# A change to a kernel

A Trainium2 kernel in raw Bass. Each change is traced through the code before it is run; then its result is given, and at the end why.

## The inputs

From the reference program:

~~~python
kernel_name = 'mk_xattn_ffn_d1_seqx_r4_db7af0'
~~~

The reference program's inputs, by name, type and shape:

~~~text
x: float32 [8, 256, 256]
ctx_1024: float32 [8, 77, 256]
itok_BxS_0_1023: int32 [8, 256]
itok_BxS2_0_2047: int32 [8, 77]
L0_xattn_q1_w: float32 [256, 256]
L0_xattn_q2_w: float32 [256, 256]
L0_xattn_kv1_w: float32 [512, 256]
L0_xattn_kv2_w: float32 [512, 256]
L0_xattn_proj_w: float32 [256, 256]
L0_xattn_proj_b: float32 [256]
L0_xattn_norm_w: float32 [256]
L0_xattn_lambda_1: float32 [1, 16, 1, 1]
L0_xattn_lambda_2: float32 [1, 16, 1, 1]
L0_ffn_gate_w: float32 [8, 256]
L0_ffn_gate_up_proj: float32 [8, 2048, 256]
L0_ffn_down_proj: float32 [8, 256, 1024]
~~~

## The kernel

This version passes the check below. Parts that the changes do not touch are left out, as marked.

~~~python
from contextlib import ExitStack
import numpy as np
import concourse.bass as bass
from concourse import mybir
F32 = mybir.dt.float32
BF16 = mybir.dt.bfloat16
F16 = mybir.dt.float16
I32 = mybir.dt.int32
U32 = mybir.dt.uint32
ALU = mybir.AluOpType
ACT = mybir.ActivationFunctionType
AX = mybir.AxisListType
P = 128
B, S, D = 8, 256, 256
SK = 77
H, HD = 16, 16
E, FF = 8, 1024
T = B * S
TT = T // P
TPB = S // P
KC = D // P
FC = FF // P
CAP = 512
SUB = CAP // P
NS = (2 * T + E * (CAP - 1)) // CAP
NTP = NS * SUB
CANDS = (288, 304, 320, 352, 384, 448, CAP)
NM = (T - 1) // CANDS[0]
SCALE = HD ** -0.5
VW = HD + 1
W1N, W2N = KC * 2 * FF, FC * D
EW = 2 * (W1N + W2N)
CH = 1024
NCH = (W1N + W2N) // CH
EARLY = 4
STG = 2
# ... lines 37 to 47 stand in the diff
    ctx = ExitStack()
    with ctx:
        def sb(name, shape, dt):
            return ctx.enter_context(nc.sbuf_tensor(name, shape, dt))
        def sem(name):
            return ctx.enter_context(nc.semaphore(name))
        WE = sb("WE", [P, E, EW], BF16)
        FB = sb("FB", [P, 26624 // 2], BF16)
        identf = sb("identf", [P, P], F32)
        ident = identf[:, :].bitcast(BF16).rearrange("p (n two) -> p n two", two=2)[:, :, 1]
        slot_tok = sb("slot_tok", [P, NTP], I32)
        slot_w = sb("slot_w", [P, NTP], F32)
        slot_at = sb("slot_at", [1, 2 * NS], I32)
        def carver(flat, limit):
            at = [0]
            def take(n, dt=F32, parts=P):
                size = n * (2 if dt in (BF16, F16) else 4) // 2
                size += size % 2
                v = flat[0:parts, at[0]:at[0] + size]
                at[0] += size
                assert at[0] <= limit, (at[0], limit)
# ... lines 69 to 71 left out
        tail = late[:, 3 * EW:4 * EW]
        big = carver(late, 3 * EW)
        att = carver(FB[:, :], 3072)
        setup = carver(tail, EW)
        qst = [big(H * S, BF16).rearrange("p (h q) -> p h q", h=H) for _ in range(2)]
        kst = [big(H * 2 * SK, BF16).rearrange("p (h n) -> p h n", h=H) for _ in range(2)]
# ... lines 78 to 100 left out
        sumsq = big(TPB)
        rc = big(2 * H).rearrange("p (a h) -> p a h", a=2)
        lams = big(3 * H).rearrange("p (a h) -> p a h", a=3)
        normw = big(KC)
        negh = big(2)
        xn = att(TPB * D).rearrange("p (t n) -> p t n", t=TPB)
        xnT = att(KC * S).rearrange("p (k n) -> p k n", k=KC)
        qh = att(4 * S, BF16).rearrange("p (m n) -> p m n", m=4)
        wk_sb = setup(KC * 2 * D).rearrange("p (k n) -> p k n", k=KC)
        wv_sb = setup(KC * D).rearrange("p (k n) -> p k n", k=KC)
        ctx_sb = setup(KC * B * SK).rearrange("p (k n) -> p k n", k=KC)
        kh = setup(4 * B * SK, BF16).rearrange("p (m n) -> p m n", m=4)
        kl = setup(4 * B * SK, BF16).rearrange("p (m n) -> p m n", m=4)
# ... lines 114 to 120 stand in the diff
        r_before, r_ones = after(P, BF16), after(P, BF16)
# ... lines 122 to 128 stand in the diff
        tables = carver(FB[:, 1024:7168], 6144)
        oneh = tables(2 * TT * P, F16).rearrange("p (g n j) -> p g n j", n=P, j=JL)
        here = tables(2 * TT * NTP, F16).rearrange("p (g n j) -> p g n j", n=NTP, j=JL)
# ... lines 132 to 158 stand in the diff
        hid = [ffb(CAP) for _ in range(2)]
        hT = [ffb(2 * CAP, BF16).rearrange("p (s n) -> p s n", s=2) for _ in range(3)]
        yT = ffb(KC * CAP).rearrange("p (k n) -> p k n", k=KC)
        y_sb = [ffb(D) for _ in range(2)]
        spare = carver(FB[:, 7680:13312], 5632)
# ... lines 164 to 170 stand in the diff
        A5, A6, A7 = bank[5], bank[6], bank[7]
        up_bank, turn_bank = [bank[0:2], bank[2:4]], bank[7]
        first_bank = bank[6], bank[7], bank[5], bank[0]
        def turned_bank(n):
            return turn_bank if n < 2 * NS - 1 else bank[0]
        def y_bank(s, kc):
            return bank[4 + (KC * s + kc) % 3]
        QROWS = 3 * HD + 2
        qd = [nc.dram_tensor(f"q_parts{p}", [2, QROWS, H, S], BF16, kind="Internal").ap() for p in range(2)]
        kd = nc.dram_tensor("k_parts", [2, 3 * HD, H, B * SK], BF16, kind="Internal").ap()
        xs = nc.dram_tensor("x_parts", [T + SUB * P, 2 * D], BF16, kind="Internal").ap()
        wd = nc.dram_tensor("w_parts", [P, 2 * W2N], BF16, kind="Internal").ap()
        const_ready = sem("const_ready")
# ... lines 184 to 226 left out
        rms_ready = sem("rms_ready")
        otr_mm = sem("otr_mm")
        oT_ready = sem("oT_ready")
        pj_mm = sem("pj_mm")
        xd_in = sem("xd_in")
        xm1_ready = sem("xm1_ready")
        xm_ready = sem("xm_ready")
        ln2_stats = sem("ln2_stats")
        ln2_var = sem("ln2_var")
        ln2_rstd = sem("ln2_rstd")
        x2_ready = sem("x2_ready")
        x2h_ready = sem("x2h_ready")
        x2l_ready = sem("x2l_ready")
# ... lines 240 to 245 stand in the diff
        route_d = sem("route_d")
        route_a = sem("route_a")
        route_m = sem("route_m")
# ... lines 249 to 254 stand in the diff
        slots_ready = sem("slots_ready")
        rconst_ready = sem("rconst_ready")
        xgt_mm = sem("xgt_mm")
        xgT_by_act = sem("xgT_by_act")
        xgT_by_dve = sem("xgT_by_dve")
        xg_turned = [sem(f"xg_turned{p}") for p in range(2)]
        g_mm = sem("g_mm")
        sil_ready = sem("sil_ready")
        h_ready = sem("h_ready")
        hi_ready = sem("hi_ready")
        lo_ready = sem("lo_ready")
        d_mm = sem("d_mm")
# ... lines 267 to 269 left out
        dve_step = sem("dve_step")
# ... lines 271 to 288 left out
        PE_PLAN = (
            ("DT", 0, -1), ("S", 2, 0), ("SC", 2, 1), ("S", 3, 0), ("X2", 0, -2), ("SC", 3, 1), ("S", 4, 0), ("S", 5, 0), ("PV", 0, 0),
            ("OT", 0, -1), ("S", 6, 0), ("S", 7, 0), ("SC", 4, 1), ("SC", 5, 1), ("DT", 1, -1), ("PJ", 0, -1), ("SC", 6, 1), ("S", 8, 0),
            ("S", 9, 0), ("SC", 7, 1), ("PV", 1, 0), ("XT", 0, 3), ("LG", 0, -2), ("SC", 8, 1), ("SC", 9, 1), ("X2", 1, -2), ("S", 10, 0),
            ("S", 11, 0), ("SC", 10, 1), ("Q", 0, 3), ("SC", 11, 1), ("OT", 1, -1), ("S", 12, 0), ("PV", 2, 0), ("S", 13, 0), ("PJ", 1, -1),
            ("MT", 0, 1), ("S", 14, 0), ("S", 15, 0), ("LG", 1, -2), ("Q", 1, 3), ("PV", 3, 0), ("SC", 0, 2), ("S", 0, 1), ("S", 1, 1), ("SC", 1, 2))
# ... lines 295 to 314 left out
        PE_END = (("X2", Z), ("DT", Z + 2), ("DT", Z + 3), ("X2", Z + 1), ("LG", Z), ("OT", Z + 2), ("PJ", Z + 2), ("OT", Z + 3), ("LG", Z + 1),
                  ("PJ", Z + 3), ("X2", Z + 2), ("X2", Z + 3), ("LG", Z + 2), ("LG", Z + 3))
# ... lines 317 to 320 left out
        END_BANK = {("X2", Z + 1): 0, ("LG", Z): 1, ("PJ", Z + 3): 0, ("LG", Z + 1): 4, ("OT", Z + 3): 6, ("X2", Z + 2): 5, ("LG", Z + 2): 2,
                    ("X2", Z + 3): 6, ("LG", Z + 3): 1}
        def bank_no(kind, n):
            return END_BANK.get((kind, n), {"OT": 5, "PJ": 7, "X2": 7, "LG": 5}[kind])
# ... lines 325 to 348 left out
        def parts(n):
            _, o, apart = piece(ATT[n])
# ... lines 351 to 354 left out
        def late_parts(j):
            n, at = LATE[j]
            _, o, apart = piece(n)
            return [WE[:, n // NCH, x + at:x + at + CH // 2] for x in (o, o + apart)]
# ... lines 359 to 365 left out
        def _(sp):
# ... lines 367 to 395 left out
            def load_late(j):
                n, at = LATE[j]
# ... lines 398 to 405 left out
                sp.dma_start(late_stage[j % LSTG], piece(n)[0][:, at:at + CH // 2]).then_inc(late_in[j % LSTG], 16)
# ... lines 407 to 512 left out
            def park_in():
                sp.wait_ge(split_out, 64)
                sp.wait_ge(late_lo, len(LATE) - NU)
                sp.dma_start(WE[:, E - 1, 2 * W1N:EW], wd).then_inc(parked_in, 16)
# ... lines 517 to 519 left out
            for s in range(NS - 1):
# ... lines 521 to 529 left out
        def _(pool):
            pool_count = [0]
            def step(ins, n=pool_count):
                ins.then_inc(pool_step, 1)
                n[0] += 1
                pool.wait_ge(pool_step, n[0])
            step(nc.gpsimd.memset(identf[:, :], 0.0))
            nc.gpsimd.affine_select(out=identf[:, :], in_=identf[:, :], compare_op=ALU.not_equal, fill=1.0, base=0,
                                    pattern=[[-1, P]], channel_multiplier=1).then_inc(const_ready, 1)
            step(nc.gpsimd.memset(negh, -0.5))
            def lo_part(n, quarter):
                hi, lo = parts(n)
                c = slice(quarter * CH // 4, (quarter + 1) * CH // 4)
                pool.wait_ge(w_hi, n + 1)
                nc.gpsimd.tensor_tensor(lo[:, c], stage[n % STG][:, c], hi[:, c], ALU.subtract).then_inc(w_lo, 1)
# ... lines 545 to 556 stand in the diff
                nc.gpsimd.memset(r_one8, 1.0).then_inc(rconst_ready, 1)
                step(nc.gpsimd.memset(r_reset.rearrange("p e t -> p (e t)"), 1.0))
                nc.gpsimd.memset(r_reset[:, :, 0:1], 0.0).then_inc(rconst_ready, 1)
            def add_epsilon(w, t, src, src_sem, k, mul, eps, done):
                pool.wait_ge(src_sem, k + 1)
                nc.gpsimd.tensor_scalar(veps[:, w, t:t + 1], src, mul, eps, ALU.mult, ALU.add).then_inc(done, 1)
            def inverse_root(w, t, src_sem, k, done):
                pool.wait_ge(src_sem, k + 1)
                nc.gpsimd.tensor_tensor(rstd[:, w, t:t + 1], veps[:, w, t:t + 1], negh[:, 0:1], ALU.pow).then_inc(done, 1)
            def ln1(b):
                for t in range(TPB):
                    add_epsilon(0, t, mv[:, 0, t, 1:2], ln1_stats, TPB * b + t, 1.0, 1e-5, ln1_var)
                    inverse_root(0, t, ln1_var, TPB * b + t, ln1_rstd)
# ... lines 570 to 581 left out
            routing_constants()
            for kind, i, b in steps(POOL_PLAN):
                if kind == "RS":
                    add_epsilon(0, i, mv[:, 0, i, 1:2], ln1_stats, TPB * b + i, 1.0, 1e-5, ln1_var)
                    inverse_root(0, i, ln1_var, TPB * b + i, ln1_rstd)
                if kind == "RM":
                    add_epsilon(2, i, sumsq[:, i:i + 1], ss_ready, TPB * b + i, 1.0 / D, 1e-6, rms_var)
                    inverse_root(2, i, rms_var, TPB * b + i, rms_ready)
                if kind == "R2":
                    add_epsilon(1, i, mv[:, 1, i, 1:2], ln2_stats, TPB * b + i, 1.0, 1e-5, ln2_var)
                    inverse_root(1, i, ln2_var, TPB * b + i, ln2_rstd)
                if kind == "L" and piece_of(b, i // 4) is not None:
                    lo_part(piece_of(b, i // 4), i % 4)
# ... lines 595 to 600 stand in the diff
                    pool.wait_ge(xgt_mm, c - 3)
                if c >= 6:
                    pool.wait_ge(xg_turned[c % 2], 16 * (c // 2 - 2))
                pool.indirect_dma_start(out=gathered(c), out_offset=None, in_=xs,
                                        in_offset=bass.IndirectOffsetOnAxis(ap=slot_tok[:, c:c + 1].bitcast(U32), axis=0),
                                        ).then_inc((xg_first if 2 <= c < 4 else xg_in)[c % 2], 16)
            def scatter(c):
                pool.wait_ge(y_ready, c + 1)
                if c >= SUB and c % SUB == 0:
                    for p in range(2):
                        pool.wait_ge(y_out[p], 8 * c)
                pool.indirect_dma_start(out=out, out_offset=bass.IndirectOffsetOnAxis(ap=slot_tok[:, c:c + 1].bitcast(U32), axis=0),
                                        in_=result_tile(c), in_offset=None, compute_op=ALU.add).then_inc(y_out[c % 2], 16)
            for c in range(SUB + 2):
                gather(c)
            for s in range(NS):
                if s + 1 < NS:
# ... lines 618 to 622 left out
                if s + 2 < NS:
# ... lines 624 to 628 left out
            for i in range(SUB):
                scatter(SUB * (NS - 1) + i)
            for p in range(2):
                pool.wait_ge(y_out[p], 8 * NTP)
        @block.scalar
        def _(act):
# ... lines 635 to 671 left out
            def oT_copy(n):
# ... lines 673 to 675 left out
                nc.scalar.activation(oT, bank[bank_no("OT", n)][:, 0:KC * P], ACT.Copy).then_inc(oT_ready, 1)
# ... lines 677 to 681 left out
            def x2T_copy(n):
# ... lines 683 to 687 left out
                nc.scalar.activation(x2T_of(n), bank[bank_no("X2", n)][:, 0:KC * P], ACT.Copy).then_inc(x2T_ready, 1)
            xnT_copy(0)
            for m in range(4):
                act.wait_ge(kv_mm, m + 1)
                for n in range(2):
                    w = B * SK // 2
                    nc.scalar.activation(kh[:, m, n * w:(n + 1) * w], bank[2 * m + n][:, 0:w], ACT.Copy, scale=SCALE).then_inc(kh_ready, 1)
# ... lines 695 to 705 left out
            def difference(j):
                act.wait_ge(diff_mm, j + 1)
                nc.scalar.activation(late_parts(j)[1], bank[(3, 4)[j % 2]][:, :], ACT.Copy).then_inc(diff_ready, 1)
# ... lines 709 to 737 left out
            for j in range(NU):
                if j == 1:
                    act.wait_ge(route_d, 1)
                    nc.scalar.activation(r_exp, r_diff, ACT.Exp).then_inc(route_a, 1)
# ... lines 742 to 764 left out
            for s in range(NS):
# ... lines 766 to 774 left out
            hidden_hi(FC * NS - 1)
            yT_copy(NS - 1, 0)
        @block.vector
        def _(dve):
            count = [0]
            def step(ins):
                count[0] += 1
                ins.then_inc(dve_step, 1)
                dve.wait_ge(dve_step, count[0])
# ... lines 784 to 790 left out
            def ln1_norm(b):
                for t in range(TPB):
# ... lines 793 to 795 left out
                    nc.vector.tensor_scalar(xn[:, t, :], xa[:, t, :], mv[:, 0, t, 0:1], rstd[:, 0, t:t + 1],
                                            ALU.subtract, ALU.mult).then_inc(xn_ready, 1)
            for n in range(3):
                nc.vector.memset(bank[n][:, (462, 462, 308)[n]:512], 0.0).then_inc(bank_ready, 1)
# ... lines 800 to 808 left out
            for m in range(4):
                dve.wait_ge(kh_ready, 2 * m + 2)
                for n in range(2):
                    w = B * SK // 2
                    c = slice(n * w, (n + 1) * w)
                    ins = nc.vector.scalar_tensor_tensor(out=kl[:, m, c], in0=bank[2 * m + n][:, 0:w], scalar=SCALE, in1=kh[:, m, c],
                                                         op0=ALU.mult, op1=ALU.subtract)
                ins.then_inc(kl_ready, 1)
            def q_lo(b, a):
                dve.wait_ge(qh_ready, 2 * b + a + 1)
                m = slice(2 * a, 2 * a + 2)
                nc.vector.tensor_tensor(ql[:, m, :].rearrange("p m n -> p (m n)"), (A6, A7)[a][:, :], qh[:, m, :].rearrange("p m n -> p (m n)"),
                                        ALU.subtract).then_inc(ql_ready, 1)
            def maxima(b, g):
# ... lines 823 to 825 left out
                nc.vector.tensor_reduce(mx[:, t, :, heads[0]:heads[0] + k].rearrange("p a h -> p h a"),
                                        sc_bank[g % 2][:, 0:2 * SK * k].rearrange("p (h a k) -> p h a k", a=2, k=SK), AX.X, ALU.max).then_inc(mx_ready, 1)
            def negate(b):
# ... lines 829 to 833 left out
                step(nc.vector.tensor_scalar(hi, src, -1.0, None, ALU.mult))
                nc.vector.scalar_tensor_tensor(out=lo, in0=src, scalar=-1.0, in1=hi,
                                               op0=ALU.mult, op1=ALU.subtract).then_inc(mneg_ready, 1)
# ... lines 837 to 847 left out
            for k in range(KC):
                nc.vector.tensor_scalar(pj_sb[:, k, :], pj_sb[:, k, :], normw[:, k:k + 1], None, ALU.mult).then_inc(pj_ready, 1)
            step(nc.vector.tensor_tensor(lams[:, 2, :], lams[:, 1, :], lams[:, 0, :], ALU.subtract))
            step(nc.vector.tensor_scalar(lams[:, 2, :], lams[:, 2, :], -0.1, None, ALU.add))
# ... lines 852 to 855 left out
            for kind, i, b in steps(DVE_PLAN, DVE_END):
# ... lines 857 to 867 left out
                if kind == "DV":
# ... lines 869 to 873 left out
                    step(nc.vector.reciprocal(rc, u[:, :, :, HD]))
                    step(nc.vector.tensor_tensor(rc[:, 1, :], rc[:, 1, :], lams[:, 2, :], ALU.mult))
                    if n - 1 > 0:
                        dve.wait_ge(pj_mm, n - 1)
                    step(nc.vector.tensor_tensor(o_ab[:, i].rearrange("p a (h d) -> p a h d", h=H), u[:, :, :, 0:HD],
                                                 rc.unsqueeze(3).broadcast_to([P, 2, H, HD]), ALU.mult))
                    nc.vector.tensor_tensor(o_sb[:, i, :], o_ab[:, i, 0, :], o_ab[:, i, 1, :], ALU.add).then_inc(o_ready, 1)
                if kind == "P1":
# ... lines 882 to 886 left out
                    nc.vector.scalar_tensor_tensor(out=xmid[:, i, :], in0=bank[bank_no("PJ", n)][:, 0:D], scalar=rstd[:, 2, i:i + 1], in1=xd[:, i, :],
                                                   op0=ALU.mult, op1=ALU.add).then_inc(xm1_ready, 1)
                if kind == "P2":
                    dve.wait_ge(xm1_ready, n + 1)
                    nc.vector.tensor_tensor(xmid[:, i, :], xmid[:, i, :], bias_bc, ALU.add).then_inc(xm_ready, 1)
# ... lines 892 to 894 left out
                if kind == "N2":
                    dve.wait_ge(ln2_rstd, n + 1)
                    if b > 0:
                        dve.wait_ge(x2t_mm, TPB * (b - 1) + i + 1)
                        dve.wait_ge(x2l_ready, TPB * (b - 1) + i + 1)
                    nc.vector.tensor_scalar(x2[:, i, :], xmid[:, i, :], mv[:, 1, i, 0:1], rstd[:, 1, i:i + 1],
                                            ALU.subtract, ALU.mult).then_inc(x2_ready, 1)
                if kind == "XL":
                    dve.wait_ge(x2h_ready, n + 1)
                    nc.vector.tensor_tensor(x2s[:, i, 1, :], x2[:, i, :], x2s[:, i, 0, :], ALU.subtract).then_inc(x2l_ready, 1)
                if kind == "LC":
                    if n == TT - 5:
# ... lines 907 to 948 stand in the diff
            step(nc.vector.tensor_reduce(r_extra, r_over, AX.X, ALU.add))
            step(nc.vector.tensor_reduce(r_fits, r_extra, AX.X, ALU.add))
            step(nc.vector.tensor_scalar(r_fits, r_fits, float(NS - E), None, ALU.is_le))
            step(nc.vector.tensor_tensor(r_extra, r_extra, bc(r_fits, E), ALU.mult))
            step(nc.vector.tensor_reduce(r_nt, r_extra.rearrange("p j e -> p e j"), AX.X, ALU.max))
            step(nc.vector.tensor_scalar(r_nt, r_nt, 1.0, None, ALU.add))
            step(nc.vector.tensor_tensor_scan(r_end, r_one8, r_nt, 0.0, ALU.mult, ALU.add))
            step(nc.vector.reciprocal(r_inv, r_nt))
            step(nc.vector.tensor_tensor(r_inv, r_inc[:, :, TT - 1], r_inv, ALU.mult))
            step(nc.vector.tensor_scalar(r_sizei, r_inv, 1.0, float(CAP), ALU.add, ALU.min))
# ... lines 959 to 1012 stand in the diff
            for i in (1, 3):
                dve.wait_ge(xgt_mm, i + 1)
                nc.vector.tensor_copy(xgT[0][:, :, i * P:(i + 1) * P],
                                      first_bank[i][:, 0:2 * P].bitcast(BF16).rearrange("p (c n) -> p c n", c=4)).then_inc(xgT_by_dve, 1)
            def hidden(k):
                dve.wait_ge(sil_ready, k + 1)
                nc.vector.tensor_tensor(hid[k % 2], hid[k % 2], up_bank[k % 2][1][:, :], ALU.mult).then_inc(h_ready, 1)
            def hidden_lo(k):
                dve.wait_ge(hi_ready, k + 1)
                nc.vector.tensor_tensor(hT[k % 3][:, 1, :], hid[k % 2], hT[k % 3][:, 0, :], ALU.subtract).then_inc(lo_ready, 1)
            def yT_copy(s):
                dve.wait_ge(d_mm, FC * (s + 1))
# ... lines 1025 to 1027 left out
            def result(c):
                dve.wait_ge(yt_mm, c // 2 + 1)
                if LAST <= c < LAST + 2:
                    dve.wait_ge(xg_turned[c % 2], 32 * (NS - 1))
# ... lines 1032 to 1036 left out
                nc.vector.tensor_scalar(result_tile(c), turned, slot_w[:, c:c + 1], None, ALU.mult).then_inc(y_ready, 1)
            def late_lo_part(j):
                dve.wait_ge(late_hi, j + 1)
                hi, lo = late_parts(j)
                nc.vector.tensor_tensor(lo, late_stage[j % LSTG], hi, ALU.subtract).then_inc(late_lo, 1)
            for s in range(NS):
                for c in range(FC):
# ... lines 1044 to 1047 left out
                    if c in (4, 5, 7) and 0 < s < NS - 1:
# ... lines 1049 to 1051 left out
                    if s == NS - 1 and c in (4, 6, 7):
                        result(SUB * (s - 1) + (4, 0, 6, 7).index(c))
                    if s == NS - 1 and c == 4:
# ... lines 1055 to 1057 left out
            hidden_lo(FC * NS - 1)
            yT_copy(NS - 1)
            for c in range(LAST, NTP):
                result(c)
        @block.tensor
        def _(pe):
            taken = {n: None for n in range(8)}
            def bank_for(n, sem_name, value):
# ... lines 1066 to 1068 left out
                return bank[n]
# ... lines 1070 to 1136 left out
            def turned(src, src_sem, n, done, bank_no, taken_by):
                pe.wait_ge(src_sem, n + 1)
                A = bank_for(bank_no, taken_by, n + 1)
# ... lines 1140 to 1142 left out
            def product(src, src_sem, n, weights, width, done, bank_no, taken_by):
                pe.wait_ge(src_sem, n + 1)
                A = bank_for(bank_no, taken_by, n + 1)
# ... lines 1146 to 1153 left out
            for m in range(4):
                if m == 3:
                    pe.wait_ge(xnT_ready, 1)
                for n in range(2):
                    for k in range(KC):
                        ins = nc.tensor.matmul(bank[2 * m + n][:, 0:w], wk_sb[:, k, m * P:(m + 1) * P], ctx_sb[:, k, n * w:(n + 1) * w],
# ... lines 1160 to 1181 left out
            def differences(n):
                for j in range(unit[0], unit[0] + n):
                    if j == 0:
                        pe.wait_ge(neg_ready, 1)
                        pe.wait_ge(o_ready, TT)
                        pe.wait_ge(lg_ready, TT - 2)
# ... lines 1188 to 1191 left out
                    to = bank[(3, 4)[j % 2]][:, :]
# ... lines 1193 to 1195 left out
            for kind, i, b in steps(PE_PLAN, PE_END):
# ... lines 1197 to 1205 left out
                if kind == "Q":
                    queries(b, i)
                if kind == "SC":
                    scores_for_max(b, i)
                if kind == "MT":
                    transposed_max(b)
                if kind == "DT":
                    heads_to_tokens(n, i)
                if kind == "OT":
                    turned(o_sb[:, i, :], o_ready, n, otr_mm, bank_no(kind, n), oT_ready)
                if kind == "PJ":
                    product(oT, oT_ready, n, pj_sb, D, pj_mm, bank_no(kind, n), xm1_ready)
                if kind == "X2":
# ... lines 1219 to 1227 stand in the diff
            for j in range(2 * TT):
                if j == TT:
                    differences(UNITS[2])
                if j % (2 * TT // RG) == 0:
                    pe.wait_ge(route_t, 2 * (j // (2 * TT // RG) + 1))
# ... lines 1233 to 1238 stand in the diff
                    pe.wait_ge(route_w, 2 * (j // (2 * TT // RG) + 1))
                g, o = j // JL, j % JL
                ins = nc.tensor.matmul(bank[1][:, 0:2 * NTP], oneh[:, g, :, o], rtab[:, g, 1:3, :, o].rearrange("p k n -> p (k n)"),
# ... lines 1242 to 1261 stand in the diff
                    if s == 0:
                        pe.wait_ge(xgT_by_act, 2)
                        pe.wait_ge(xgT_by_dve, 2)
                    else:
                        for i in range(2):
                            pe.wait_ge(xg_turned[i], 32 * s)
                    if EARLY < s < E:
                        pe.wait_ge(late_lo, min((s - EARLY + 1) * 2 * NCH, len(LATE)) - NU)
                    if s == E - 1:
                        pe.wait_ge(parked_in, 16)
                if k == 1:
                    pe.wait_ge(diff_ready, NU)
                if k >= 2:
                    pe.wait_ge(h_ready, k - 1)
                terms = [(kc, wpart, part) for kc in range(KC) for wpart, part in ((0, 0), (0, 1), (1, 0))]
                for gu in range(2):
                    to = up_bank[k % 2][gu][:, :].shape_from_register(long[s % 2])
                    for z, (kc, wpart, part) in enumerate(terms):
                        o = wpart * W1N + kc * 2 * FF + gu * FF + c * P
                        ins = nc.tensor.matmul(to, wf[:, bass.ds(at + o, P)], xgT[s % 2][:, 2 * part + kc, :].shape_from_register(long[s % 2]),
                                               start=(z == 0), stop=(z == len(terms) - 1))
                ins.then_inc(g_mm, 1)
            def down(s, c, at):
                k = FC * s + c
                pe.wait_ge(lo_ready, k + 1)
                for kc in range(KC):
                    before = KC * s + kc - 3
                    if c == 0 and before >= 0:
                        pe.wait_ge(yT_ready[before % KC], before // KC + 1)
                    to = y_bank(s, kc)[:, :].shape_from_register(long[s % 2])
                    for wpart, part in ((0, 0), (0, 1), (1, 0)):
# ... lines 1293 to 1295 left out
                        ins = nc.tensor.matmul(to, wf[:, bass.ds(at + o, P)], hT[k % 3][:, part, :].shape_from_register(long[s % 2]),
                                               start=first, stop=last, skip_group_check=True)
                ins.then_inc(d_mm, 1)
            def turned_result(s, half):
                for kc in range(KC):
                    pe.wait_ge(yT_ready[kc], s + 1)
                if 0 < 2 * s + half < 2 * NS - 1:
                    pe.wait_ge(y_ready, 2 * (2 * s + half))
                for i in range(2):
                    r = (2 * half + i) * P
                    for kc in range(KC):
                        ins = nc.tensor.transpose(turned_bank(2 * s + half)[:, i * D + kc * P:i * D + (kc + 1) * P], yT[:, kc, r:r + P], identf[:, :])
                ins.then_inc(yt_mm, 1)
            differences(UNITS[4])
            turned_rows(0)
# ... lines 1311 to 1319 stand in the diff
            for s in range(NS):
                for c in range(FC):
                    up(s, c, at[s])
                    if c >= 2:
                        down(s, c - 2, at[s])
                    elif s > 0:
                        down(s - 1, FC - 2 + c, at[s - 1])
                    if c == 3 and s > 0:
                        turned_result(s - 1, 0)
                    if c == (6 if s < NS - 1 else 5) and s > 0:
                        turned_result(s - 1, 1)
                    if c == 3 and s + 1 < NS:
                        set_length(s + 1)
            down(NS - 1, FC - 2, at[NS - 1])
            down(NS - 1, FC - 1, at[NS - 1])
            turned_result(NS - 1, 0)
            turned_result(NS - 1, 1)
# ... lines 1337 to 1367 left out
~~~

## The check

Each version is built for the chip and then run in the instruction-level simulator with its race detector on. The run must end, and the outputs must be finite and agree with the reference within bounds. A version can fail by a data race, a semaphore race, a deadlock, NaN or inf, wrong values, a read of memory that it has not written, or a refusal by the build. The simulator fills memory that was never written with NaN and refuses most reads of bytes that still belong to an earlier tile.

## Change 1, to the kernel above

~~~diff
--- before.py
+++ after.py
@@ -37,11 +37,12 @@
 ATT = [*range(EARLY * NCH), E * NCH - 2, E * NCH - 1]
 LATE = [(n, half * CH // 2) for n in range(EARLY * NCH, E * NCH - 2) for half in range(2)]
 LSTG = 4
-UNITS = (2, 10, 1, 1, 2, 1)
+UNITS = (1, 7, 2, 2, 4, 1)
 NU = sum(UNITS)
 FILL = [FC * s + c for s, chunks in enumerate(((3, 4, 5, 6), (3,), (1, 3, 5, 6, 7), (1, 3, 5, 6, 7), (1, 2, 3, 5, 6, 7), (1, 2, 3, 5, 6, 7))) for c in chunks]
 FILL_HI = [k - 1 if k >= 2 * FC and k % FC == 1 else k for k in FILL]
 JL = 4
+MIDDLE = (P - 1) / 2
 LAST = NTP - SUB
 RG = 4
 def moe_attention_kernel(nc, x, ctxT, wqT, wkT, wvT, projT, proj_b, norm_w, lam1, lam2, gateT, w1, w2, out):
@@ -114,7 +115,7 @@
         after = carver(tail, 2 * W1N)
         oT, x2T, sq_junk = after(KC * P), after(KC * P), after(D)
         split = [after(2 * CH, BF16).rearrange("p (s n) -> p s n", s=2) for _ in range(2)]
-        r_rank = after(TT * E).rearrange("p (t e) -> p t e", t=TT)
+        r_rank = after(E)
         r_iota = after(P)
         r_tok = after(TT)
         r_pad = after(NTP)
@@ -122,7 +123,10 @@
         r_one8 = after(E)
         r_multiple = after(len(CANDS) * NM).rearrange("p (j m) -> p j m", m=NM)
         r_reset = after(TT * E).rearrange("p (e t) -> p e t", e=E)
-        r_cols = after(P * JL, F16).rearrange("p (n j) -> p n j", j=JL)
+        r_cols = after(NTP * JL, F16).rearrange("p (n j) -> p n j", j=JL)
+        r_places = after(P * JL, F16).rearrange("p (n j) -> p n j", j=JL)
+        r_centred = after(P)
+        r_zeros = after(P, BF16)
         r_toks = after(2 * TT, F16).rearrange("p (g j) -> p g j", j=JL)
         nident = after(P, BF16)
         rt = carver(late[:, 2 * EW:3 * EW], EW)
@@ -132,27 +136,26 @@
         rtab = rt(2 * TT * 3 * NTP, F16).rearrange("p (g k n j) -> p g k n j", k=3, n=NTP, j=JL)
         te = lambda v: v.rearrange("p (t e) -> p t e", t=TT)
         et = lambda v: v.rearrange("p (e t) -> p e t", e=E)
-        r_eq, r_key, r_two = te(rt(TT * E)), te(rt(TT * E)), te(rt(TT * E))
-        r_oh = [te(rt(TT * E)) for _ in range(2)]
-        r_tot, r_inc, r_slot, r_part = (et(rt(TT * E)) for _ in range(4))
+        r_key, r_oh = (rt(2 * TT * E).rearrange("p (c t e) -> p c t e", c=2, t=TT) for _ in range(2))
+        r_inc, r_slot, r_part = (et(rt(TT * E)) for _ in range(3))
         r_parti = et(rt(TT * E, I32))
         r_over = rt(len(CANDS) * E * NM).rearrange("p (j e m) -> p j e m", j=len(CANDS), e=E)
         r_extra = rt(len(CANDS) * E).rearrange("p (j e) -> p j e", e=E)
         r_fits = rt(len(CANDS))
         sm = carver(FB[:, :], 1024)
-        r_mask = et(sm(TT * E, BF16))
-        r_m1, r_m2, r_top, r_diff, r_exp = (sm(TT) for _ in range(5))
+        r_mask = te(sm(TT * E, BF16))
+        r_diff, r_exp = sm(TT), sm(TT)
         r_w = sm(2 * TT)
         r_wh, r_wl = rt(2 * TT, F16), rt(2 * TT, F16)
         r_sl = sm(2 * TT)
         r_tile, r_pos = (sm(2 * TT, F16).rearrange("p (g j) -> p g j", j=JL) for _ in range(2))
-        r_sli, r_tilei, r_posi = sm(2 * TT, I32), sm(2 * TT, I32), sm(2 * TT, I32)
+        r_tilei = sm(2 * TT, I32)
         r_nt, r_end, r_start, r_base, r_inv, r_size, r_gap, r_last = (rt(E) for _ in range(8))
         r_sizei = rt(E, I32)
         r_tab = rt(2 * NTP).rearrange("p (k n) -> p k n", k=2)
         r_free = rt(NTP)
-        r_exf, r_lenf = rt(NS), rt(NS)
         r_past, r_here, r_left = (rt(NS * E).rearrange("p (i e) -> p i e", e=E) for _ in range(3))
+        r_sums = rt(2 * NS * E).rearrange("p (k i e) -> p k i e", k=2, e=E)
         ffb = carver(FB[:, :], 13312)
         xg = [ffb(2 * D, BF16) for _ in range(2)]
         xgT = [ffb(4 * CAP, BF16).rearrange("p (c n) -> p c n", c=4) for _ in range(2)]
@@ -164,7 +167,8 @@
         pr = [tail[:, 2 * W1N + 1024 * n:2 * W1N + 1024 * (n + 1)].bitcast(F32) for n in range(4)] + [spare(512) for _ in range(4)]
         late_stage = [tail[:, 2 * W1N + CH * n:2 * W1N + CH * (n + 1)].bitcast(F32) for n in range(LSTG)]
         stage = [FB[:, 3072 + 2 * CH * n:3072 + 2 * CH * (n + 1)].bitcast(F32) for n in range(STG)]
-        logits = FB[:, 7168:7168 + 2 * TT * E].bitcast(F32).rearrange("p (t e) -> p t e", t=TT)
+        r_max = te(FB[:, 7168:7168 + 2 * TT * E].bitcast(F32))
+        r_idx = te(FB[:, 7424:7424 + 2 * TT * E].bitcast(U32))
         banks = ctx.enter_context(nc.psum_tensor("bank", [P, 8, 512], F32))
         bank = [banks[:, i, :] for i in range(8)]
         sc_bank, st_bank, v_bank, ot_bank = bank[0:2], bank[2:4], bank[4:6], bank[4]
@@ -240,6 +244,7 @@
         x2t_mm = sem("x2t_mm")
         x2T_ready = sem("x2T_ready")
         lg_mm = sem("lg_mm")
+        top_ready = sem("top_ready")
         lg_ready = sem("lg_ready")
         w_hi = sem("w_hi")
         w_lo = sem("w_lo")
@@ -249,6 +254,7 @@
         route_t = sem("route_t")
         route_w = sem("route_w")
         route_mm = sem("route_mm")
+        sizes_ready = sem("sizes_ready")
         idx_ready = sem("idx_ready")
         w_ready = sem("w_ready")
         bank_ready = sem("bank_ready")
@@ -545,12 +551,14 @@
             def routing_constants():
                 pool.wait_ge(v_ready, B)
                 pool.wait_ge(kd_out, 16 * 6)
-                step(nc.gpsimd.memset(r_ones, 1.0))
-                nc.gpsimd.iota(r_rank, [[0, TT], [-1, E]], base=E, channel_multiplier=0, allow_small_or_imprecise_dtypes=True).then_inc(rconst_ready, 1)
-                nc.gpsimd.iota(r_iota, [[1, P]], base=0, channel_multiplier=0, allow_small_or_imprecise_dtypes=True).then_inc(rconst_ready, 1)
+                nc.gpsimd.memset(r_ones, 1.0).then_inc(rconst_ready, 1)
+                step(nc.gpsimd.memset(r_zeros, 0.0))
+                nc.gpsimd.iota(r_rank, [[1, E]], base=0, channel_multiplier=0, allow_small_or_imprecise_dtypes=True).then_inc(rconst_ready, 1)
+                step(nc.gpsimd.iota(r_iota, [[1, P]], base=0, channel_multiplier=0, allow_small_or_imprecise_dtypes=True))
+                nc.gpsimd.tensor_scalar(r_centred, r_iota, 1.0, -MIDDLE, ALU.mult, ALU.add).then_inc(rconst_ready, 1)
                 nc.gpsimd.iota(r_tok, [[P, TT]], base=1, channel_multiplier=1, allow_small_or_imprecise_dtypes=True).then_inc(rconst_ready, 1)
                 nc.gpsimd.iota(r_pad.rearrange("p (s i) -> p s i", i=SUB), [[0, NS], [P, SUB]], base=T + 1, channel_multiplier=1, allow_small_or_imprecise_dtypes=True).then_inc(rconst_ready, 1)
-                nc.gpsimd.affine_select(out=r_before, in_=r_ones, compare_op=ALU.is_gt, fill=0.0, base=0,
+                nc.gpsimd.affine_select(out=r_before, in_=r_zeros, compare_op=ALU.is_gt, fill=-1.0, base=0,
                                         pattern=[[1, P]], channel_multiplier=-1).then_inc(rconst_ready, 1)
                 for j, size in enumerate(CANDS):
                     nc.gpsimd.iota(r_multiple[:, j, :], [[size, NM]], base=size, channel_multiplier=0, allow_small_or_imprecise_dtypes=True).then_inc(rconst_ready, 1)
@@ -595,6 +603,25 @@
             for i in range(TPB):
                 pool.wait_ge(xm_out[i], 16 * B)
                 pool.wait_ge(x2_out[i], 16 * B)
+            pool.wait_ge(sizes_ready, 1)
+            slot_no = r_iota[:, 0:NS].unsqueeze(2).broadcast_to([P, NS, E])
+            every = lambda v: v.unsqueeze(1).broadcast_to([P, NS, E])
+            step(nc.gpsimd.tensor_tensor(r_past, slot_no, every(r_end), ALU.subtract))
+            step(nc.gpsimd.tensor_scalar(r_past, r_past, 0.0, None, ALU.is_ge))
+            step(nc.gpsimd.tensor_tensor(r_here, slot_no, every(r_start), ALU.subtract))
+            step(nc.gpsimd.tensor_scalar(r_left, r_here, 0.0, None, ALU.is_ge))
+            step(nc.gpsimd.tensor_tensor(r_past, r_left, r_past, ALU.subtract))
+            step(nc.gpsimd.tensor_tensor(r_here, r_here, every(r_size), ALU.mult))
+            step(nc.gpsimd.tensor_tensor(r_left, every(r_inc[:, :, TT - 1]), r_here, ALU.subtract))
+            step(nc.gpsimd.tensor_tensor(r_left, r_left, every(r_size), ALU.subtract))
+            step(nc.gpsimd.tensor_scalar(r_left, r_left, 0.0, None, ALU.min))
+            step(nc.gpsimd.tensor_tensor(r_left, r_left, every(r_size), ALU.add))
+            step(nc.gpsimd.tensor_tensor(r_sums[:, 1], r_left, r_past, ALU.mult))
+            step(nc.gpsimd.tensor_tensor(r_sums[:, 0], r_past, r_rank.unsqueeze(1).broadcast_to([P, NS, E]), ALU.mult))
+            for n in (4, 2, 1):
+                step(nc.gpsimd.tensor_tensor(r_sums[:, :, :, 0:n], r_sums[:, :, :, 0:n], r_sums[:, :, :, n:2 * n], ALU.add))
+            step(nc.gpsimd.tensor_scalar(slot_at[:, 0:NS], r_sums[0:1, 0, :, 0], float(E - 1), float(EW), ALU.min, ALU.mult))
+            nc.gpsimd.tensor_scalar(slot_at[:, NS:2 * NS], r_sums[0:1, 1, :, 0], 1.0, float(CAP), ALU.max, ALU.min).then_inc(slots_ready, 1)
             pool.wait_ge(idx_ready, 1)
             def gather(c):
                 if c in (4, 5):
@@ -907,42 +934,29 @@
                         dve.wait_ge(kd_out, 16 * 6)
                         dve.wait_ge(v_ready, B)
                         nc.vector.tensor_scalar(nident, identf[:, :], -1.0, None, ALU.mult).then_inc(neg_ready, 1)
-                        dve.wait_ge(rconst_ready, 7 + len(CANDS))
-                        nc.vector.tensor_copy(r_cols, r_iota.unsqueeze(2).broadcast_to([P, P, JL]))
+                        dve.wait_ge(rconst_ready, 8 + len(CANDS))
+                        nc.vector.tensor_copy(r_cols, r_iota[:, 0:NTP].unsqueeze(2).broadcast_to([P, NTP, JL]))
+                        nc.vector.tensor_copy(r_places, r_centred.unsqueeze(2).broadcast_to([P, P, JL]))
                         for c in range(2):
                             g = slice(c * TT // JL, (c + 1) * TT // JL)
                             nc.vector.tensor_copy(r_toks[:, g, :], r_tok.rearrange("p (g j) -> p g j", j=JL))
                     dve.wait_ge(lg_mm, n + 1)
-                    nc.vector.tensor_copy(logits[:, n, :], bank[bank_no("LG", n)][:, 0:E]).then_inc(lg_ready, 1)
+                    token_logits = bank[bank_no("LG", n)][:, 0:E]
+                    nc.vector.max(out=r_max[:, n, :], in_=token_logits).then_inc(top_ready, 1)
+                    dve.wait_ge(top_ready, n + 1)
+                    nc.vector.max_index(out=r_idx[:, n, :], in_max=r_max[:, n, :], in_values=token_logits).then_inc(lg_ready, 1)
             def bc(v, n):
                 return v.unsqueeze(2).broadcast_to([P, v.shape[1], n])
             dve.wait_ge(lg_ready, TT)
-            dve.wait_ge(rconst_ready, 7 + len(CANDS))
-            prev = logits
-            for c, m in ((0, r_m1), (1, r_m2)):
-                step(nc.vector.tensor_reduce(m, prev, AX.X, ALU.max))
-                if c == 1:
-                    nc.vector.tensor_tensor(r_diff, r_m2, r_m1, ALU.subtract).then_inc(route_d, 1)
-                step(nc.vector.tensor_tensor(r_eq, prev, bc(m, E), ALU.is_equal))
-                step(nc.vector.tensor_tensor(r_key, r_eq, r_rank, ALU.mult))
-                step(nc.vector.tensor_reduce(r_top, r_key, AX.X, ALU.max))
-                step(nc.vector.tensor_tensor(r_oh[c], r_key, bc(r_top, E), ALU.is_equal))
-                if c == 0:
-                    step(nc.vector.scalar_tensor_tensor(out=r_two, in0=r_oh[0], scalar=-3.0e38, in1=logits, op0=ALU.mult, op1=ALU.add))
-                    prev = r_two
-            nc.vector.tensor_tensor(r_mask.rearrange("p e t -> p t e"), r_oh[0], r_oh[1], ALU.add).then_inc(route_m, 1)
-            dve.wait_ge(route_a, 1)
-            step(nc.vector.tensor_scalar(r_w[:, 0:TT], r_exp, 1.0, None, ALU.add))
-            step(nc.vector.reciprocal(r_w[:, 0:TT], r_w[:, 0:TT]))
-            step(nc.vector.tensor_tensor(r_w[:, TT:2 * TT], r_exp, r_w[:, 0:TT], ALU.mult))
-            step(nc.vector.tensor_copy(r_wh, r_w))
-            step(nc.vector.tensor_tensor(r_wl, r_w, r_wh, ALU.subtract))
+            dve.wait_ge(rconst_ready, 8 + len(CANDS))
+            chosen = r_idx[:, :, 0:2].rearrange("p t c -> p c t").unsqueeze(3).broadcast_to([P, 2, TT, E])
+            step(nc.vector.tensor_tensor(r_oh, r_rank.unsqueeze(1).unsqueeze(1).broadcast_to([P, 2, TT, E]), chosen, ALU.is_equal))
+            nc.vector.tensor_tensor(r_mask, r_oh[:, 0], r_oh[:, 1], ALU.add).then_inc(route_m, 1)
+            nc.vector.tensor_tensor(r_diff, r_max[:, :, 1], r_max[:, :, 0], ALU.subtract).then_inc(route_d, 1)
             dve.wait_ge(route_mm, 1)
             flat = lambda v: v.rearrange("p e t -> p (e t)")
-            step(nc.vector.tensor_copy(flat(r_tot), bank[1][:, 0:P]))
-            step(nc.vector.tensor_tensor_scan(flat(r_inc), flat(r_reset), flat(r_tot), 0.0, ALU.mult, ALU.add))
-            step(nc.vector.tensor_tensor(flat(r_slot), flat(r_inc), flat(r_tot), ALU.subtract))
-            step(nc.vector.tensor_tensor(flat(r_slot), flat(r_slot), bank[0][:, 0:P], ALU.add))
+            step(nc.vector.tensor_tensor_scan(flat(r_inc), flat(r_reset), bank[1][:, 0:P], 0.0, ALU.mult, ALU.add))
+            step(nc.vector.tensor_tensor(flat(r_slot), flat(r_inc), bank[0][:, 0:P], ALU.add))
             J = len(CANDS)
             step(nc.vector.tensor_tensor(r_over, r_inc[:, :, TT - 1].unsqueeze(1).unsqueeze(3).broadcast_to([P, J, E, NM]),
                                          r_multiple.unsqueeze(2).broadcast_to([P, J, E, NM]), ALU.is_gt))
@@ -959,54 +973,43 @@
             step(nc.vector.tensor_copy(r_size, r_sizei))
             step(nc.vector.reciprocal(r_inv, r_size))
             step(nc.vector.tensor_tensor(r_start, r_end, r_nt, ALU.subtract))
-            step(nc.vector.tensor_scalar(r_base, r_start, float(CAP), None, ALU.mult))
+            nc.vector.tensor_scalar(r_base, r_start, float(CAP), -MIDDLE, ALU.mult, ALU.add).then_inc(sizes_ready, 1)
+            dve.wait_ge(sizes_ready, 1)
             step(nc.vector.tensor_scalar(r_gap, r_size, -1.0, float(CAP), ALU.mult, ALU.add))
             step(nc.vector.scalar_tensor_tensor(out=r_part, in0=r_slot, scalar=0.25, in1=bc(r_inv, TT), op0=ALU.add, op1=ALU.mult))
             step(nc.vector.tensor_scalar(r_parti, r_part, -0.5, None, ALU.add))
             step(nc.vector.tensor_tensor(r_part, r_parti, bc(r_gap, TT), ALU.mult))
             step(nc.vector.tensor_tensor(r_slot, r_slot, bc(r_base, TT), ALU.add))
             step(nc.vector.tensor_tensor(r_slot, r_slot, r_part, ALU.add))
-            for c in range(2):
-                step(nc.vector.tensor_tensor(r_key, r_oh[c], r_slot.rearrange("p e t -> p t e"), ALU.mult))
-                step(nc.vector.tensor_reduce(r_sl[:, c * TT:(c + 1) * TT], r_key, AX.X, ALU.add))
-            step(nc.vector.tensor_copy(r_sli, r_sl))
-            step(nc.vector.tensor_single_scalar(r_tilei, r_sli, 7, ALU.arith_shift_right))
-            step(nc.vector.tensor_single_scalar(r_posi, r_sli, P - 1, ALU.bitwise_and))
+            step(nc.vector.tensor_tensor(r_key, r_oh, r_slot.rearrange("p e t -> p t e").unsqueeze(1).broadcast_to([P, 2, TT, E]), ALU.mult))
+            step(nc.vector.tensor_reduce(r_sl.rearrange("p (c t) -> p c t", c=2), r_key, AX.X, ALU.add))
             halves = lambda v: v.rearrange("p (g j) -> p g j", j=JL)
+            step(nc.vector.tensor_scalar(r_tilei, r_sl, 1.0 / P, None, ALU.mult))
             step(nc.vector.tensor_copy(r_tile, halves(r_tilei)))
-            step(nc.vector.tensor_copy(r_pos, halves(r_posi)))
+            step(nc.vector.scalar_tensor_tensor(out=r_pos, in0=r_tile, scalar=-float(P), in1=halves(r_sl), op0=ALU.mult, op1=ALU.add))
             dve.wait_ge(w_lo, 4 * len(ATT))
             for q in range(RG):
                 G = 2 * TT // JL // RG
                 g = slice(q * G, (q + 1) * G)
                 def spread(v, n):
                     return v[:, g, :].unsqueeze(2).broadcast_to([P, G, n, JL])
-                step(nc.vector.tensor_tensor(here[:, g], r_cols[:, 0:NTP, :].unsqueeze(1).broadcast_to([P, G, NTP, JL]), spread(r_tile, NTP), ALU.is_equal))
-                nc.vector.tensor_tensor(oneh[:, g], r_cols.unsqueeze(1).broadcast_to([P, G, P, JL]), spread(r_pos, P), ALU.is_equal).then_inc(route_t, 1)
+                step(nc.vector.tensor_tensor(here[:, g], r_cols.unsqueeze(1).broadcast_to([P, G, NTP, JL]), spread(r_tile, NTP), ALU.is_equal))
+                nc.vector.tensor_tensor(oneh[:, g], r_places.unsqueeze(1).broadcast_to([P, G, P, JL]), spread(r_pos, P), ALU.is_equal).then_inc(route_t, 1)
                 nc.vector.tensor_tensor(rtab[:, g, 0], here[:, g], spread(r_toks, NTP), ALU.mult).then_inc(route_t, 1)
             dve.wait_ge(route_mm, 2)
             toks = bank[2][:, 0:NTP]
             step(nc.vector.scalar_tensor_tensor(out=r_free, in0=toks, scalar=0.0, in1=r_pad, op0=ALU.is_equal, op1=ALU.mult))
             nc.vector.scalar_tensor_tensor(out=slot_tok[:, :], in0=toks, scalar=-1.0, in1=r_free, op0=ALU.add, op1=ALU.add).then_inc(idx_ready, 1)
+            dve.wait_ge(route_a, 1)
+            step(nc.vector.tensor_scalar(r_w[:, 0:TT], r_exp, 1.0, None, ALU.add))
+            step(nc.vector.reciprocal(r_w[:, 0:TT], r_w[:, 0:TT]))
+            step(nc.vector.tensor_tensor(r_w[:, TT:2 * TT], r_exp, r_w[:, 0:TT], ALU.mult))
+            step(nc.vector.tensor_copy(r_wh, r_w))
+            step(nc.vector.tensor_tensor(r_wl, r_w, r_wh, ALU.subtract))
             for q in range(RG):
                 g = slice(q * G, (q + 1) * G)
                 for k, v in ((1, halves(r_wh)), (2, halves(r_wl))):
                     nc.vector.tensor_tensor(rtab[:, g, k], here[:, g], spread(v, NTP), ALU.mult).then_inc(route_w, 1)
-            every = lambda v: v.unsqueeze(1).broadcast_to([P, NS, E])
-            slot_no = bc(r_iota[:, 0:NS], E)
-            step(nc.vector.tensor_tensor(r_past, slot_no, every(r_end), ALU.is_ge))
-            step(nc.vector.tensor_reduce(r_exf, r_past, AX.X, ALU.add))
-            step(nc.vector.tensor_scalar(slot_at[:, 0:NS], r_exf[0:1, :], float(E - 1), float(EW), ALU.min, ALU.mult))
-            step(nc.vector.tensor_tensor(r_here, slot_no, every(r_start), ALU.is_ge))
-            step(nc.vector.tensor_tensor(r_here, r_here, r_past, ALU.subtract))
-            step(nc.vector.tensor_tensor(r_last, r_start, r_size, ALU.mult))
-            step(nc.vector.tensor_tensor(r_last, r_last, r_inc[:, :, TT - 1], ALU.add))
-            step(nc.vector.tensor_tensor(r_left, slot_no, every(r_size), ALU.mult))
-            step(nc.vector.tensor_tensor(r_left, every(r_last), r_left, ALU.subtract))
-            step(nc.vector.tensor_tensor(r_left, r_left, every(r_size), ALU.min))
-            step(nc.vector.tensor_tensor(r_left, r_left, r_here, ALU.mult))
-            step(nc.vector.tensor_reduce(r_lenf, r_left, AX.X, ALU.add))
-            nc.vector.tensor_scalar(slot_at[:, NS:2 * NS], r_lenf[0:1, :], 1.0, float(CAP), ALU.max, ALU.min).then_inc(slots_ready, 1)
             dve.wait_ge(route_mm, 3)
             step(nc.vector.tensor_copy(r_tab.rearrange("p k n -> p (k n)"), bank[1][:, 0:2 * NTP]))
             nc.vector.tensor_tensor(slot_w[:, :], r_tab[:, 0, :], r_tab[:, 1, :], ALU.add).then_inc(w_ready, 1)
@@ -1219,9 +1222,17 @@
                     turned(x2[:, i, :], x2_ready, n, x2t_mm, bank_no(kind, n), x2T_ready)
                 if kind == "LG":
                     product(x2T_of(n), x2T_ready, n, gate_sb, E, lg_mm, bank_no(kind, n), lg_ready)
+            long = [nc.tensor.shape_register(n) for n in range(2)]
+            clamped = "the pool engine bounds the table by min and max before it stores it"
+            def slot_table():
+                _, v = nc.values_load_multi_w_load_instructions(slot_at[0:1, :], engines=[pe.engine], min_val=0, max_val=(E - 1) * EW,
+                                                                skip_runtime_bounds_check_because=clamped)
+                return v[0:NS], [nc.s_assert_within(n, 1, CAP, skip_runtime_bounds_check_because=clamped) for n in v[NS:2 * NS]]
+            def set_length(s):
+                pe.move_shape([long[s % 2]], [[(1, length[s])]])
             differences(UNITS[0])
             pe.wait_ge(route_m, 1)
-            mask = r_mask.rearrange("p e t -> p (e t)")
+            mask = r_mask.rearrange("p t e -> p e t")
             nc.tensor.matmul(bank[0][:, 0:P], r_before, mask, start=True, stop=True)
             nc.tensor.matmul(bank[1][:, 0:P], r_ones, mask, start=True, stop=True).then_inc(route_mm, 1)
             differences(UNITS[1])
@@ -1233,6 +1244,9 @@
                 g, o = j // JL, j % JL
                 ins = nc.tensor.matmul(bank[2][:, 0:NTP], oneh[:, g, :, o], rtab[:, g, 0, :, o], start=(j == 0), stop=(j == 2 * TT - 1))
             ins.then_inc(route_mm, 1)
+            pe.wait_ge(slots_ready, 1)
+            at, length = slot_table()
+            set_length(0)
             differences(UNITS[3])
             for j in range(2 * TT):
                 if j % (2 * TT // RG) == 0:
@@ -1242,20 +1256,12 @@
                                        start=(j == 0), stop=(j == 2 * TT - 1))
             ins.then_inc(route_mm, 1)
             wf = WE[:, :, :].rearrange("p e n -> p (e n)")
-            long = [nc.tensor.shape_register(n) for n in range(2)]
             def turned_rows(i):
                 pe.wait_ge((xg_in if i < 2 else xg_first)[i % 2], 16)
                 A = first_bank[i][:, 0:2 * P].bitcast(BF16)
                 for c in range(4):
                     ins = nc.tensor.transpose(A[:, c * P:(c + 1) * P], gathered(i)[:, c * P:(c + 1) * P], ident[:, :])
                 ins.then_inc(xgt_mm, 1)
-            clamped = "the vector engine bounds the table by min and max before it stores it"
-            def slot_table():
-                _, v = nc.values_load_multi_w_load_instructions(slot_at[0:1, :], engines=[pe.engine], min_val=0, max_val=(E - 1) * EW,
-                                                                skip_runtime_bounds_check_because=clamped)
-                return v[0:NS], [nc.s_assert_within(n, 1, CAP, skip_runtime_bounds_check_because=clamped) for n in v[NS:2 * NS]]
-            def set_length(s):
-                pe.move_shape([long[s % 2]], [[(1, length[s])]])
             def up(s, c, at):
                 k = FC * s + c
                 if c == 0:
@@ -1311,9 +1317,6 @@
             turned_rows(1)
             differences(UNITS[5])
             turned_rows(2)
-            pe.wait_ge(slots_ready, 1)
-            at, length = slot_table()
-            set_length(0)
             turned_rows(3)
             pe.wait_ge(w_ready, 1)
             pe.wait_ge(w_lo, 4 * EARLY * NCH)
~~~

### Trace

1. Hunks in order.
- UNITS re-split; MIDDLE = 63.5 added.
- `after` carve (tail): r_rank shrinks to E, r_cols to NTP*JL; r_places, r_centred and r_zeros are new.
- `rt` and `sm` carves: r_key and r_oh gain a c axis, r_mask becomes t-major, the r_m1, r_tot and r_sli family goes, r_sums is new. `r_diff, r_exp = sm(TT), sm(TT)` and `r_w = sm(2 * TT)` stay in FB[0:1024].
- logits at FB 7168 becomes r_max, and r_idx is added at FB 7424.
- Semaphores top_ready and sizes_ready are new.
- Pool constants: one more counted increment, and r_before changes sign.
- Pool now builds slot_at after sizes_ready.
- DVE LC step: max and max_index from the LG bank.
- DVE routing: the weight chain (route_a, r_w, r_wh, r_wl) moves below the idx_ready increment.
- PE: mask view changes, and the slot table load and set_length(0) move before differences(UNITS[3]).

2. UNITS: the old sum is 2+10+1+1+2+1 = 17 and the new one is 1+7+2+2+4+1 = 17. NU is unchanged, so `late_lo ... - NU` and `diff_ready, NU` keep their values.

3. Does `after` still fit 2*W1N = 8192 bf16 elements? The fixed head is 512*3 + 2*2048 = 5632. Then r_rank 16 (5648), r_iota 256 (5904), r_tok 32 (5936), r_pad with NTP = 60 takes 120 (6056), r_before and r_ones 256 (6312), r_one8 16 (6328), r_multiple 7*7*2 = 98 (6426), r_reset 256 (6682), r_cols 240 (6922), r_places 512 (7434), r_centred 256 (7690), r_zeros 128 (7818), r_toks 32 (7850), nident 128 (7978). 7978 is below 8192. In `rt`, the nine TT*E float tables (2304) become 1024+768 = 1792, r_sums adds 480 and r_exf/r_lenf return 60, so that carve shrinks.

4. Constant counts: r_ones, r_rank, r_centred, r_tok, r_pad, r_before make 6; 7 multiples; r_one8 and r_reset make 2. The total is 15, and DVE waits `8 + len(CANDS)` = 15. r_zeros is stepped before affine_select reads it, and r_iota before r_centred. PE reads r_ones and r_before after route_m, which DVE raises after that wait.

5. Is the new r_before arithmetic right? affine_select keeps 0 where i - p > 0, otherwise -1. Bank 0 therefore holds minus the count over p >= i, and r_inc plus it is the count strictly before token i. The old value was r_inc - r_tot + prefix, which is the same number. The scan takes bank[1] as its one PSUM input, and the next add takes bank[0] only, so each VectorE instruction has a single PSUM tensor. The mask view "p t e -> p e t" still presents 128 columns in e-major order from a t-major tile.

6. max over 8 PSUM logits into r_max, then top_ready n+1, then max_index reads r_max. The wait covers the same-engine read-after-write. lg_ready now comes after the second PSUM read, so bank reuse by LG is still guarded. r_max is FB 7168:7424 and r_idx FB 7424:7680; `tables` ends at 7168 and `spare` begins at 7680. hT[0] lies over these bytes but is written in the expert loop, after the route reads. r_rank now holds 0..7 and r_idx converts to fp32 for is_equal; both are exact.

7. Tile and place: r_base = start*512 - 63.5, so r_sl = slot - 63.5. Slot 0 gives -0.496 and rounds to 0; slot 127 gives 0.496 and rounds to 0; slot 128 gives 0.504 and rounds to 1. r_pos = r_sl - 128*tile lies in -63.5..63.5, exact in fp16, and r_places holds the same values. r_base's step is replaced by sizes_ready and a wait, so r_gap and the later reads remain ordered.

8. Pool slot table: r_end, r_start, r_size, r_inc all precede sizes_ready. For NS = 15, past = (i>=start) - (i>=end), and left = min(total - (i-start)*size - size, 0) + size, as before. The tree add 4, 2, 1 folds E = 8, each stepped. Unused slots give expert 0 instead of 7 with length clamped to 1; those weights are finite and loaded. All operands are SBUF, legal for GpSimd.

9. Could the moved table load deadlock? PE waits slots_ready after raising route_mm to 2. Pool needs xm_out, x2_out and sizes_ready, none of which follow that PE wait in the printed lines. DVE reaches sizes_ready after route_mm 1. It closes.

10. The moved weight chain. `.then_inc(idx_ready, 1)` comes first, then `dve.wait_ge(route_a, 1)`, then r_w is written from r_exp, then reciprocal, multiply, copy to r_wh and the r_wl subtraction. Where are r_exp and r_w? sm begins at FB 0: r_mask 0:128, r_diff 128:160, r_exp 160:192, r_w 192:256.

11. Who else uses FB[0:256] at that time? `ffb = carver(FB[:, :], 13312)` begins at FB 0 as well, and its first pieces are `xg = [ffb(2 * D, BF16) for _ in range(2)]`, so xg[0] = FB[0:512] and xg[1] = FB[512:1024]. Pool passes `pool.wait_ge(idx_ready, 1)` and issues gather(0), whose only semaphore condition in the function is for c in (4,5) and c >= 6.

12. Is gathered(0) xg[0]? Its definition is left out. The printed reuse rule decides strongly: gather(4) waits `xgt_mm, c - 3` = 1, which is turned_rows(0) finished reading, and gather(5) waits 2. So 0 and 4 share a buffer, 1 and 5 share the other, while 2 and 3 use xg_first. A row of xs is 2*D bf16 = 512, the size of xg. tables starting at FB 1024 also leaves xg free of live route tables.

13. Does anything order the r_w work before gather(0)? Before the change the chain ended before idx_ready, and only r_wh and r_wl, in `rt`, were read afterwards. Now idx_ready is raised before five DVE instructions that touch FB[160:256]. Pool's other waits (xm_out, x2_out, sizes_ready) are earlier still; slots_ready is Pool's own work. route_w and w_ready are not waited on by gather. The gather's DMA write to FB[0:512] and the DVE accesses to r_exp and r_w are therefore unordered on every schedule. ScalarE's write of r_exp is not waited on through route_a before idx_ready either.

14. Consequence if timing hits: bf16 rows replace r_exp or r_w, giving wrong weights; or r_w lands in the gathered rows of slot tile 0. The race detector needs no bad timing.

15. Weighing: sizes, counts, arithmetic and PE order hold. The one fault is the late use of r_exp and r_w beneath xg[0] after idx_ready. It rests on the unseen `gathered`, which the xgt_mm reuse waits pin down well. The forecast is a data race between DVE and the gather DMA.

Verdict before the run: it fails with a data race (chance of passing: 13 in 100).

### Result

The version failed with a data race.

~~~text
RaceCondition: Single-core race (core 0)
WRITE(FB) without proper synchronization with prior op READ(FB) which is DVE instruction #449, but this WRITE is only synchronized with DVE instructions through #448. The current op is SDMA packets on SWDGE queue 0 (qPoolDynamic) engines 0,1,2,3,4,5,6,7,8,9,10,11,12,13,14,15 (#0 on engine 0).
Prior Instruction I-4453 : DVE TensorScalarPtr wait:S[route_a]>=1 out=[dt.float32@FB_set+96:[[6656, 128], [1, 16]]] in=[dt.float32@FB_set+80:[[6656, 128], [1, 16]], 1] op0=AluOpType.add reverse0=False op1=AluOpType.bypass reverse1=False apply_transpose=False is_tensor_scalar_addr=False is_scalar_tensor_tensor=False is_tensor_tensor_scan=False negate_second_output=False  update:S[dve_step]++1
Current Instruction I-1210 :  PL DMACopy out=[dt.bfloat16@FB_set:[[13312, 128], [1, 512]]] in=[dt.bfloat16@x_parts_set:[[512, 2560], [1, 512]], dt.uint32@slot_tok_set:[[60, 128], [1, 1]], R[Pool_last_index_1208]] queue=qPoolDynamic mode=Copy oob_is_err=True cce_op=AluOpType.bypass single_packet=False ant_dge_precooked=False  update:S[xg_in0]+=16
~~~

## Trying a fix

Step 13's fault: DVE #449 is the first `r_w` add, reading `r_exp` at fp32 80 while `gather(0)`, ordered only through #448, writes 512 bf16 over `FB`. `r_diff`, `r_exp` and `r_w` need bytes outside `xg`; `rt` keeps the late weight chain.

~~~diff
--- before.py
+++ after.py
@@ -138,4 +138,5 @@
         et = lambda v: v.rearrange("p (e t) -> p e t", e=E)
         r_key, r_oh = (rt(2 * TT * E).rearrange("p (c t e) -> p c t e", c=2, t=TT) for _ in range(2))
+        r_diff, r_exp, r_w = rt(TT), rt(TT), rt(2 * TT)
         r_inc, r_slot, r_part = (et(rt(TT * E)) for _ in range(3))
         r_parti = et(rt(TT * E, I32))
@@ -145,6 +146,4 @@
         sm = carver(FB[:, :], 1024)
         r_mask = te(sm(TT * E, BF16))
-        r_diff, r_exp = sm(TT), sm(TT)
-        r_w = sm(2 * TT)
         r_wh, r_wl = rt(2 * TT, F16), rt(2 * TT, F16)
         r_sl = sm(2 * TT)
~~~

The late chain leaves `FB`; ScalarE's `r_diff` read and `r_exp` write leave it too. The new bytes lie in the former `r_oh[1]`, which DVE wrote this early in the passing kernel. `rt` grows by 128 to 10614 of 12288, 36 past its old end, where Pool writes `r_sums` after `sizes_ready`. Left-out users of those bytes, and anything after the first gather, such as values, remain the risk; a pass is expected. Chance of passing: 83 in 100.

The patched version passed the check.

The pass confirms in the simulator that moving all three buffers into `rt` cures the fault; the patched version was not run on a chip. No wait is added, and the late weight chain and the early `idx_ready` both stay. The price is 128 more bf16 elements of `rt`. That left-out users of its last 36 elements, and of the 128 that the three buffers now take, are ordered is supported by the race detector's pass, not by printed lines. Putting the chain back ahead of `idx_ready`, as before the change, would also order it, but would give up that part of the change; it was not tried.

## Why change 1 failed

The deciding rule comes from the code and the message: a buffer's last use must precede the semaphore that releases its bytes. Before the change the weight chain ended before `idx_ready`; of its buffers only `r_wh` and `r_wl`, in `rt`, were read later. A chip would be exposed too: the Trainium skill's architecture page says engines synchronize only through semaphores and that unsynced concurrent access to the same memory is a real hazard.

The trace in hindsight. Steps 10 to 13 decided it, and their main finding holds. Step 12 inferred the left-out `gathered` from the reuse waits; the message's write at FB offset 0, 512 elements long, settles that for the first gather. Step 13's remark on ScalarE's write of `r_exp` rests partly on left-out waits, which may order it indirectly; the message names only the DVE read. The step omits ScalarE's read of `r_diff`, also under xg[0], which the same waits may order; the patch moves that buffer as well, and no run shows that it had to. Step 14's damage is possible; the run stopped at the race and does not show it. The patched version keeps the printed changes of steps 2 and 4 to 9, so its pass supports them together in the simulator and proves none alone.

To carry over. When work is moved below a semaphore increment that lets another queue start, list every buffer the moved instructions still read or write and check that, unless another wait orders the two, none shares bytes with what that queue then writes, nor any that they write with what it reads, including overlays carved from one flat tensor.
